# A change to a kernel

A Trainium2 kernel in Tile for eight cores. Each change is traced through the code before it is run; then its result is given, and at the end why.

## The inputs

From the reference program:

~~~python
kernel_name = 'mk_conv_preact_d2_conv_nchw32_r2_8fecf5'
~~~

The reference program's inputs, by name, type and shape, before any split over the cores:

~~~text
x: bfloat16 [8, 32, 192, 192]
L0_conv_w_off: bfloat16 [64, 32, 3, 3]
L0_conv_b_off: bfloat16 [64]
L0_conv_w_dcn: bfloat16 [32, 32, 3, 3]
L0_conv_b_dcn: bfloat16 [32]
L1_conv_w1: bfloat16 [32, 64]
L1_conv_b1: bfloat16 [64]
L1_conv_w2: bfloat16 [64, 288]
L1_conv_b2: bfloat16 [288]
~~~

## The kernel

This version passes the check below.

~~~python
import contextlib
import ml_dtypes
import numpy as np
from concourse import mybir
import concourse.bass as bass
from concourse.libnrt import PhysicalAddress, get_dma_mask_from_physical, logical_to_physical_core_id
BF = mybir.dt.bfloat16
F32 = mybir.dt.float32
A = mybir.AluOpType
AF = mybir.ActivationFunctionType
AX = mybir.AxisListType
BR = 25
W = 192
WP = 194
SHIFT = 92
CH = [(0, 5)] + [(5 + 4 * i, 4) for i in range(5)]
XG = [(2 * i, 2) for i in range(5)] + [(10, 1), (11, 1), (12, 1)]
ORDER = [5, 0, 1, 2, 3, 4]
SG = [(2 * i, 2) for i in range(10)] + [(20, 1), (21, 2), (23, 2)]
HW = W * W
def input_shard_spec():
    return {"x": (("core_a", "core_b"), None, None, None)}
def _const_tables():
    p = np.arange(128)
    ch = p % 32
    gm = (ch[:, None] // 2 == ch[None, :] // 2).astype(np.float32)
    cm = (ch[:, None] == ch[None, :]).astype(np.float32)
    ie = np.zeros((128, 2, 2, 2, 32), np.float32)
    for rt in range(2):
        for k in range(2):
            for c in range(32):
                for par in range(2):
                    ie[rt * 64 + k * 32 + c, par, k, par, c] = 1
    perm = np.zeros((128, 64), np.float32)
    for o in range(64):
        perm[o, (o % 2) * 32 + o // 2] = 1
    idn = np.zeros((128, 32), np.float32)
    for g in range(4):
        idn[g * 32:(g + 1) * 32] = np.eye(32)
    mk = np.zeros((128, 3, 2, 2, 32), np.float32)
    for rt in range(2):
        for pi in range(2):
            for c in range(32):
                for d in range(2):
                    for po in range(2):
                        rin = (-2 if d == 0 else 0) + pi
                        rout = -1 + po
                        kh = rin - rout + 1
                        if 0 <= kh < 3:
                            mk[rt * 64 + pi * 32 + c, kh, d, po, c] = 1
    cb = np.concatenate([a.reshape(128, -1) for a in (ie, perm, idn, mk)], axis=1).astype(ml_dtypes.bfloat16)
    cf = np.concatenate([gm, cm], axis=1)
    return cf, cb
def _core_tables():
    t = np.zeros((8, 128, 96), np.float32)
    p = np.arange(128)
    for pid in range(8):
        q = pid % 2
        pm = np.zeros((8, 2), np.float32)
        pm[(pid // 2) * 2:(pid // 2) * 2 + 2] = 1
        t[pid, :, 0:16] = pm.reshape(-1)
        m = np.zeros((128, 8, 2), np.float32)
        for pp in range(128):
            rt, par = pp // 64, (pp // 32) % 2
            for gi, (p0, n) in enumerate(XG):
                for k in range(2):
                    b = 2 * rt + k
                    own = []
                    for i in range(p0, p0 + n):
                        r = 2 * i + par
                        L = 25 * b + r
                        own.append(r < 25 and (L < 96 if q == 0 else L >= 4))
                    assert all(own) or not any(own)
                    m[pp, gi, k] = own[0]
        t[pid, :, 16:32] = m.reshape(128, 16)
        m = np.zeros((128, 13, 2), np.float32)
        mc = np.zeros((128, 13, 2), np.float32)
        for pp in range(128):
            b = pp // 32
            for gi, (r0, n) in enumerate(SG):
                own = [(25 * b + r < 96 if q == 0 else 25 * b + r >= 4) for r in range(r0, r0 + n)]
                assert all(own) or not any(own)
                m[pp, gi, :] = own[0]
                mc[pp, gi, :] = own[0] * n * 96
        t[pid, :, 32:58] = m.reshape(128, 26)
        t[pid, :, 58:84] = mc.reshape(128, 26)
    return t
def kernel(tc, ins, outs):
    nc = tc.nc
    x = ins["x"]
    out = outs[0]
    V, S, G, T = nc.vector, nc.scalar, nc.gpsimd, nc.tensor
    cf_np, cb_np = _const_tables()
    cf_d = nc.inline_tensor(cf_np, name="cf_tab")
    cb_d = nc.inline_tensor(cb_np, name="cb_tab")
    ct_d = nc.inline_tensor(_core_tables(), name="core_tab")
    NCB = cb_np.shape[1]
    land = nc.dram_tensor("land", [8, 32, W, W], BF)
    pid = nc.partition_id()
    R0 = (pid % 2) * SHIFT
    with contextlib.ExitStack() as es:
        const = es.enter_context(tc.tile_pool(name="const", bufs=1))
        big = es.enter_context(tc.tile_pool(name="big", bufs=1))
        big2 = es.enter_context(tc.tile_pool(name="big2", bufs=2))
        small = es.enter_context(tc.tile_pool(name="small", bufs=2))
        psO = es.enter_context(tc.tile_pool(name="psO", bufs=2, space=bass.MemoryType.PSUM))
        psS = es.enter_context(tc.tile_pool(name="psS", bufs=1, space=bass.MemoryType.PSUM))
        psC = es.enter_context(tc.tile_pool(name="psC", bufs=1, space=bass.MemoryType.PSUM))
        setup_cm = tc.tile_pool(name="setup", bufs=1)
        setup = setup_cm.__enter__()
        def psum_small():
            return psC.tile([128, 2, 512], F32, name="psc")
        xe_t = []
        def load_xe(w):
            xe = big2.tile([128, 27, W], BF, name="xe")
            xe_t.append(xe)
            for (lo, hi) in ((-1, 14), (14, 26)):
                for b in range(4):
                    a0, a1 = max(lo, 0 if b == 0 else lo), (min(hi, 25) if b == 3 else hi)
                    nc.sync.dma_start(out=xe[b * 32:(b + 1) * 32, a0 + 1:a1 + 1, :], in_=x[w][:, bass.ds(R0 + 25 * b + a0, a1 - a0), :])
        XC = {}
        for ci, (r0, n) in enumerate(CH):
            for w in range(2):
                if ci == 5 or w == 0:
                    XC[w, ci] = big.tile([128, 4, n, WP], BF, name="xc%d_%d" % (ci, w))
                else:
                    XC[w, ci] = XC[0, ci]
        def load_xw(w, ci):
            r0, n = CH[ci]
            t = XC[w, ci]
            for b in range(4):
                for d in range(3):
                    lo, hi = r0, r0 + n
                    if d == 0 and b == 0 and lo == 0:
                        lo = 1
                    if d == 2 and b == 3 and hi == 25:
                        hi = 24
                    nc.sync.dma_start(out=t[d * 32:(d + 1) * 32, b, lo - r0:hi - r0, 1:193],
                                      in_=x[w][:, bass.ds(R0 + 25 * b + lo + d - 1, hi - lo), :])
        load_xe(0)
        ct = const.tile([128, 96], F32, name="ct")
        nc.sync.dma_start(out=ct[:], in_=ct_d[bass.ds(nc.sync.partition_id(), 1)].rearrange("a p f -> (a p) f"))
        cf = const.tile([128, 256], F32, name="cf")
        nc.sync.dma_start(out=cf[:], in_=cf_d[:, :])
        cb = const.tile([128, NCB], BF, name="cb")
        nc.sync.dma_start(out=cb[:], in_=cb_d[:, :])
        wn_o = setup.tile([64, 288], BF, name="wn_o")
        nc.sync.dma_start(out=wn_o[:], in_=ins["L0_conv_w_off"].rearrange("o c a b -> o (c a b)"))
        wn_d = setup.tile([32, 288], BF, name="wn_d")
        nc.sync.dma_start(out=wn_d[:], in_=ins["L0_conv_w_dcn"].rearrange("o c a b -> o (c a b)"))
        load_xw(0, 5)
        bb = setup.tile([32, 12], BF, name="bb")
        nc.sync.dma_start(out=bb[:, 0:2], in_=ins["L0_conv_b_off"].rearrange("(c t) -> c t", t=2))
        nc.sync.dma_start(out=bb[:, 2:3], in_=ins["L0_conv_b_dcn"].rearrange("(c t) -> c t", t=1))
        nc.sync.dma_start(out=bb[:, 3:12], in_=ins["L1_conv_b2"].rearrange("(c t) -> c t", t=9))
        w1b = setup.tile([32, 64], BF, name="w1b")
        nc.sync.dma_start(out=w1b[:], in_=ins["L1_conv_w1"][:, :])
        w2b = setup.tile([64, 288], BF, name="w2b")
        nc.sync.dma_start(out=w2b[:], in_=ins["L1_conv_w2"][:, :])
        b1b = setup.tile([64, 1], BF, name="b1b")
        nc.sync.dma_start(out=b1b[:], in_=ins["L1_conv_b1"].rearrange("(p o) -> p o", o=1))
        load_xw(0, 0)
        load_xe(1)
        for ci in (1, 2, 3, 4):
            load_xw(0, ci)
        load_xw(1, 5)
        GM, CM = cf[:, 0:128], cf[:, 128:256]
        o = 0
        IE = cb[:, o:o + 256]; o += 256
        PERM = cb[0:64, o:o + 64]; o += 64
        IDN = cb[:, o:o + 32]; o += 32
        MK = cb[:, o:o + 384]; o += 384
        DXM = big.tile([128, 23, WP], BF, name="DXM")
        DXYM = big.tile([128, 22, WP], BF, name="DXYM")
        DYM = big.tile([128, 22, W], BF, name="DYM")
        D5 = [(big.tile([128, 6, WP], BF, name="DX5_%d" % w), big.tile([128, 5, WP], BF, name="DXY5_%d" % w),
               big.tile([128, 5, W], BF, name="DY5_%d" % w)) for w in range(2)]
        st_t = big.tile([128, 2, 14, WP], BF, name="S")
        x1_t = [big.tile([128, 2, 14, WP], BF, name="x1_%d" % w) for w in range(2)]
        ot = big.tile([128, 2, 2, 8, W], BF, name="ot")
        junk = big.tile([128, 9 * W], BF, name="junk")
        zt = const.tile([128, 200], BF, name="zt")
        b12 = const.tile([128, 12], F32, name="b12")
        b1f = const.tile([64, 1], F32, name="b1f")
        w1f = const.tile([32, 64], F32, name="w1f")
        w2f = const.tile([64, 9, 4, 32], BF, name="w2f")
        Wo0 = const.tile([96, 3, 64], BF, name="Wo0")
        Wd0 = const.tile([128, 2, 3, 64], BF, name="Wd0")
        msk = {"a": ct[:, 32:58].rearrange("p (g h) -> p g h", h=2), "ac": ct[:, 58:84].rearrange("p (g h) -> p g h", h=2)}
        M0, M5 = ct[:, 32:33], ct[:, 32 + 24:32 + 25]
        def act_sums(xe, a, i, r0, n):
            S.activation(out=junk[:, 0:n * W], in_=xe[:, r0 + 1:r0 + 1 + n, :].rearrange("p r w -> p (r w)"), func=AF.Identity, accum_out=a[:, 0, i:i + 1])
            S.activation(out=junk[:, 0:n * W], in_=xe[:, r0 + 1:r0 + 1 + n, :].rearrange("p r w -> p (r w)"), func=AF.Square, accum_out=a[:, 1, i:i + 1])
        MINE = []
        def stats_first(w):
            xe = xe_t[w]
            a = small.tile([128, 2, 4], F32, name="asum")
            mine = small.tile([128, 2], F32, name="mine")
            if w == 0:
                act_sums(xe, a, 0, 14, 7)
                act_sums(xe, a, 1, 21, 4)
                NG = 7
                st = small.tile([128, NG, 2, 3], F32, name="st")
                for gi, (r0, n) in enumerate(SG[:NG]):
                    V.bn_stats(st[:, gi, :, :].rearrange("p a b -> p (a b)"), xe[:, r0 + 1:r0 + 1 + n, :].rearrange("p r w -> p (r w)"))
                s1 = small.tile([128, 3, NG * 2], F32, name="s1")
                mk1, mkc = msk["a"][:, 0:NG], msk["ac"][:, 0:NG]
                sv = s1[:].rearrange("p a (g h) -> p a g h", h=2)
                V.tensor_tensor(out=sv[:, 0], in0=st[:, :, :, 1], in1=mkc, op=A.mult)
                V.tensor_tensor(out=sv[:, 1], in0=sv[:, 0], in1=st[:, :, :, 1], op=A.mult)
                V.tensor_tensor(out=sv[:, 2], in0=st[:, :, :, 2], in1=mk1, op=A.mult)
                V.tensor_tensor(out=s1[:, 1, :], in0=s1[:, 1, :], in1=s1[:, 2, :], op=A.add)
                V.tensor_reduce(out=mine[:], in_=s1[:, 0:2, :], axis=AX.X, op=A.add)
                V.tensor_tensor(out=mine[:], in0=mine[:], in1=a[:, :, 0], op=A.add)
                V.scalar_tensor_tensor(out=mine[:], in0=a[:, :, 1], scalar=M5, in1=mine[:], op0=A.mult, op1=A.add)
            else:
                for i, (r0, n) in enumerate(((0, 4), (4, 8), (12, 9), (21, 4))):
                    act_sums(xe, a, i, r0, n)
                    yield
                V.tensor_tensor(out=mine[:], in0=a[:, :, 1], in1=a[:, :, 2], op=A.add)
                V.scalar_tensor_tensor(out=mine[:], in0=a[:, :, 0], scalar=M0, in1=mine[:], op0=A.mult, op1=A.add)
                V.scalar_tensor_tensor(out=mine[:], in0=a[:, :, 3], scalar=M5, in1=mine[:], op0=A.mult, op1=A.add)
            MINE.append(mine)
        def edge_rows(w):
            xe = xe_t[w]
            S.copy(xe[0:32, 0, :], xe[0:32, 2, :])
            S.copy(xe[96:128, 26, :], xe[96:128, 24, :])
        def exchange(mine, nm):
            every = small.tile([128, 8, 2], F32, name="every" + nm, bufs=1)
            with tc.collective(replica_groups=[list(range(8))], shared_outs=[every[:]], sems=1) as cc:
                cc.remote_dma_broadcast_einops(every[:], mine[:], remote_sem=cc.sems[0], repeat="R p f -> S p R f")
                cc.wait_inc(cc.sems[0], 16, acquire=[every[:]])
            return every
        def total(every):
            tmp = small.tile([128, 8, 2], F32, name="ex_tmp")
            V.tensor_tensor(out=tmp[:], in0=every[:], in1=ct[:, 0:16].rearrange("p (r f) -> p r f", f=2), op=A.mult)
            tot = small.tile([128, 2], F32, name="ex_tot")
            V.tensor_reduce(out=tot[:], in_=tmp[:].rearrange("p r f -> p f r"), axis=AX.X, op=A.add)
            return tot
        I32 = mybir.dt.int32
        def moments(pg, n):
            me = small.tile([128, 2], F32, name="me")
            V.tensor_scalar(out=me[:], in0=pg, scalar1=1.0 / n, scalar2=None, op0=A.mult)
            nm2 = small.tile([128, 1], F32, name="nm2")
            V.scalar_tensor_tensor(out=nm2[:], in0=me[:, 0:1], scalar=me[:, 0:1], in1=me[:, 1:2], op0=A.mult, op1=A.subtract)
            var = small.tile([128, 1], F32, name="var")
            V.tensor_scalar(out=var[:], in0=nm2[:], scalar1=-1.0, scalar2=1e-5, op0=A.mult, op1=A.add)
            rstd = small.tile([128, 1], F32, name="rstd")
            V.tensor_scalar(out=rstd[:].bitcast(I32), in0=var[:].bitcast(I32), scalar1=1, scalar2=None, op0=A.logical_shift_right)
            V.tensor_scalar(out=rstd[:].bitcast(I32), in0=rstd[:].bitcast(I32), scalar1=-1, scalar2=0x5F3759DF, op0=A.mult, op1=A.add)
            nt = small.tile([128, 1], F32, name="nt")
            for _ in range(3):
                V.tensor_scalar(out=nt[:], in0=rstd[:], scalar1=var[:, 0:1], scalar2=rstd[:, 0:1], op0=A.mult, op1=A.mult)
                V.tensor_scalar(out=nt[:], in0=nt[:], scalar1=-0.5, scalar2=1.5, op0=A.mult, op1=A.add)
                V.tensor_scalar(out=rstd[:], in0=rstd[:], scalar1=nt[:, 0:1], scalar2=None, op0=A.mult)
            mb = small.tile([128, 1], BF, name="mb")
            S.copy(mb[:], me[:, 0:1])
            mf = small.tile([128, 1], F32, name="mf")
            S.copy(mf[:], mb[:])
            return me, rstd, mb, mf
        def fill(eng, dst, val, shape):
            p0, p1 = shape[0]
            f = shape[1]
            if f[0] == 2:
                src = zt[p0:p1, 0:f[1]]
            else:
                src = zt[p0:p1, 0:f[1] * f[2]].rearrange("p (a b) -> p a b", b=f[2])
            if eng is S:
                S.activation(out=dst, in_=src, func=AF.Identity, bias=val[p0:p1, 0:1], scale=1.0)
            else:
                eng.tensor_scalar(out=dst, in0=src, scalar1=val[p0:p1, 0:1], scalar2=None, op0=A.add)
        NORM = {}
        def fold_first(w, tot):
            pg = psum_small()
            T.matmul(pg[:, 0, 0:2], lhsT=GM, rhs=tot[:], start=True, stop=True)
            yield
            me, rstd, mb, mf = moments(pg[:, 0, 0:2], 2.0 * HW)
            Wo = small.tile([96, 3, 64], BF, name="Wo")
            V.tensor_scalar(out=Wo[:], in0=Wo0[:], scalar1=rstd[0:96, 0:1], scalar2=None, op0=A.mult)
            Wd = small.tile([128, 2, 3, 64], BF, name="Wd")
            V.tensor_scalar(out=Wd[:], in0=Wd0[:], scalar1=rstd[:, 0:1], scalar2=None, op0=A.mult)
            yield
            pb = psum_small()
            for b in range(4):
                for xy in range(2):
                    for kw in range(3):
                        T.matmul(pb[b * 32:(b + 1) * 32, 0, xy:xy + 1], lhsT=Wo[:, kw, xy * 32:(xy + 1) * 32], rhs=mb[0:96, :], start=kw == 0, stop=kw == 2)
            for rt in range(2):
                for i in range(6):
                    T.matmul(pb[rt * 64:(rt + 1) * 64, 1, 0:1], lhsT=Wd[0:64, i // 3, i % 3, :], rhs=mb[0:64, :], start=i == 0, stop=i == 5)
            yield
            bo = small.tile([128, 2], F32, name="bo")
            V.tensor_tensor(out=bo[:], in0=b12[:, 0:2], in1=pb[:, 0, 0:2], op=A.subtract)
            V.tensor_scalar(out=bo[:], in0=bo[:], scalar1=0.5, scalar2=None, op0=A.mult)
            bd = small.tile([128, 1], F32, name="bd")
            V.tensor_tensor(out=bd[:], in0=b12[:, 2:3], in1=pb[:, 1, 0:1], op=A.subtract)
            NORM[w] = (Wo, Wd, bo, bd, mf)
        def pads_x(w, ci):
            mf = NORM[w][4]
            r0, n = CH[ci]
            t = XC[w, ci]
            fill(G, t[0:96, :, :, 0:194:193].rearrange("p a b c -> p (a b) c"), mf, ((0, 96), (3, 4 * n, 2)))
            if ci == 0:
                fill(G, t[0:32, 0, 0, :], mf, ((0, 32), (2, WP)))
            if ci == 5:
                fill(G, t[64:96, 3, n - 1, :], mf, ((64, 96), (2, WP)))
        def pads_s(w):
            mf = NORM[w][4]
            fill(G, st_t[:, :, :, 0:194:193].rearrange("p a b c -> p (a b) c"), mf, ((0, 128), (3, 28, 2)))
        def dtiles(w, ci):
            if ci == 5:
                dx, dxy, dy = D5[w]
                return dx, dxy, dy, 20, 21
            return DXM, DXYM, DYM, -1, 0
        def diffs(w, ci, E):
            r0, n = CH[ci]
            dx, dxy, dy, bx, by = dtiles(w, ci)
            xe = xe_t[w]
            lo = {0: -1, 5: 20}.get(ci, r0 + 1)
            lo2 = {0: 0, 5: 21}.get(ci, r0 + 1)
            hi = r0 + n + 1
            E.tensor_tensor(out=dx[:, lo - bx:hi - bx, 2:193], in0=xe[:, lo + 1:hi + 1, 0:191], in1=xe[:, lo + 1:hi + 1, 1:192], op=A.subtract)
            E.tensor_scalar(out=dx[:, lo - bx:hi - bx, 1:194:192], in0=dx[:, lo - bx:hi - bx, 2:193:190], scalar1=-1.0, scalar2=None, op0=A.mult)
            E.tensor_tensor(out=dxy[:, lo2 - by:hi - by, 1:194], in0=dx[:, lo2 - 1 - bx:hi - 1 - bx, 1:194], in1=dx[:, lo2 - bx:hi - bx, 1:194], op=A.subtract)
            E.tensor_tensor(out=dy[:, lo2 - by:hi - by, :], in0=xe[:, lo2:hi, :], in1=xe[:, lo2 + 1:hi + 1, :], op=A.subtract)
        def offsets(w, ci):
            Wo, Wd, bo, bd, mf = NORM[w]
            r0, n = CH[ci]
            th = [chk.tile([128, 2, 5 * W], BF, name="P2", bufs=3), chk.tile([128, 2, 5 * W], BF, name="Y2", bufs=3)]
            t = XC[w, ci]
            for xy in range(2):
                for (a0, m) in ([(0, 4)] if n == 4 else [(0, 1), (1, 4)]):
                    po = psO.tile([128, 2, 512], F32, name="po")
                    for h0 in range(0, m, 2):
                        hn = min(2, m - h0)
                        for kw in range(3):
                            for b in range(4):
                                T.matmul(po[b * 32:(b + 1) * 32, h0 // 2, 0:hn * W], lhsT=Wo[:, kw, xy * 32:(xy + 1) * 32],
                                         rhs=t[0:96, b, a0 + h0:a0 + h0 + hn, kw:kw + W], start=kw == 0, stop=kw == 2)
                    o0 = a0 * W
                    if m == 1:
                        S.activation(out=th[xy][:, 0, o0:o0 + W], in_=po[:, 0, 0:W], func=AF.Tanh, bias=bo[:, xy:xy + 1], scale=0.5)
                    else:
                        S.activation(out=th[xy][:, 0, o0:o0 + 4 * W].rearrange("p (a b) -> p a b", a=2), in_=po[:, :, 0:2 * W], func=AF.Tanh, bias=bo[:, xy:xy + 1], scale=0.5)
            return th
        def v3(ap):
            return ap.rearrange("p (r w) -> p r w", w=W)
        def sample(w, ci, th):
            r0, n = CH[ci]
            N = n * W
            dx, dxy, dy, bx, by = dtiles(w, ci)
            rx, ry = r0 - bx, r0 - by
            P2, Y2 = th
            for D2 in th:
                V.tensor_scalar(out=D2[:, 1, 0:N], in0=D2[:, 0, 0:N], scalar1=0.5, scalar2=0.0, op0=A.mult, op1=A.min)
                V.tensor_scalar(out=D2[:, 0, 0:N], in0=D2[:, 0, 0:N], scalar1=0.5, scalar2=0.0, op0=A.mult, op1=A.max)
            g = chk.tile([128, 2, 2, 5 * W], BF, name="g", bufs=1)
            for rs in range(2):
                for s in range(2):
                    V.tensor_tensor(out=v3(g[:, rs, s, 0:N]), in0=v3(P2[:, s, 0:N]), in1=dxy[:, ry + rs:ry + rs + n, 1 + s:193 + s], op=A.mult)
            yield
            V.tensor_tensor(out=g[:, :, 0, 0:N], in0=g[:, :, 0, 0:N], in1=g[:, :, 1, 0:N], op=A.add)
            for rs in range(2):
                V.tensor_tensor(out=g[:, rs, 0, 0:N], in0=g[:, rs, 0, 0:N], in1=dy[:, ry + rs:ry + rs + n, :].rearrange("p r w -> p (r w)"), op=A.add)
            a = chk.tile([128, 2, 5 * W], BF, name="a", bufs=1)
            for s in range(2):
                V.tensor_tensor(out=v3(a[:, s, 0:N]), in0=v3(P2[:, s, 0:N]), in1=dx[:, rx:rx + n, 1 + s:193 + s], op=A.mult)
            b = chk.tile([128, 2, 5 * W], BF, name="b", bufs=1)
            V.tensor_tensor(out=b[:, :, 0:N], in0=g[:, :, 0, 0:N], in1=Y2[:, :, 0:N], op=A.mult)
            yield a, b
        def gather(w, ci, a, b):
            xe = xe_t[w]
            r0, n = CH[ci]
            groups = [(r0, 0, 2 * ci + 1)] if ci else [(-1, -1, 0), (1, 1, 1)]
            for (ro, l0, pr) in groups:
                ps = psS.tile([128, 2, 512], F32, name="pss")
                single = ro < 0
                cols = W if single else 2 * W
                terms = [None, a[:, 0], a[:, 1], b[:, 0], b[:, 1]]
                pars = (0,) if single else (0, 1)
                seq = [(t, par) for t in terms for par in pars]
                for si, (t, par) in enumerate(seq):
                    for rt in range(2):
                        sl = slice(rt * 64, (rt + 1) * 64)
                        lr = l0 + (1 - par)
                        if t is None:
                            gr = ro + (1 - par) + 1
                            rhs = xe[sl, gr:gr + (1 if single else 3):(1 if single else 2), :]
                        else:
                            rhs = t[sl, :].rearrange("p (r w) -> p r w", w=W)[:, lr:lr + (1 if single else 3):(1 if single else 2), :]
                        T.matmul(ps[:, rt, 0:cols], lhsT=IE[sl, par * 128:(par + 1) * 128], rhs=rhs, start=si == 0, stop=si == len(seq) - 1)
                if single:
                    S.copy(st_t[:, :, 0, 1:193], ps[:, :, 0:W])
                else:
                    S.copy(st_t[:, :, pr:pr + 2, 1:193], ps[:, :, 0:2 * W].rearrange("p a (r w) -> p a r w", w=W))
        def halos(w):
            mf = NORM[w][4]
            cp = S.copy
            cp(st_t[32:64, :, 13, 1:193], st_t[64:96, :, 0, 1:193])
            cp(st_t[96:128, 0, 13, 1:193], st_t[0:32, 1, 0, 1:193])
            cp(st_t[0:32, :, 13, 1:193], st_t[96:128, :, 1, 1:193])
            cp(st_t[64:96, 0, 13, 1:193], st_t[32:64, 1, 1, 1:193])
            fill(S, st_t[64:128, 1, 13, :], mf, ((64, 128), (2, WP)))
            cp(st_t[96:128, :, 0, 1:193], st_t[0:32, :, 12, 1:193])
            cp(st_t[32:64, 1, 0, 1:193], st_t[64:96, 0, 12, 1:193])
            fill(S, st_t[32:64, 0, 0, :], mf, ((32, 64), (2, WP)))
        ACC = {}
        def conv2(w, gi):
            Wo, Wd, bo, bd, mf = NORM[w]
            x1 = x1_t[w]
            acc = ACC[w]
            p0, n = XG[gi]
            pc = psC.tile([128, 2, 512], F32, name="psc")
            t = XC[w, min(p0 // 2, 5)]
            q0 = CH[min(p0 // 2, 5)][0]
            for par in ((1, 0) if p0 == 12 else (0,)):
                for k in (1, 0):
                    for rt in range(2):
                        b = 2 * rt + k
                        if p0 < 12:
                            for pr in range(2):
                                sl = 2 * p0 + pr + 1 - q0
                                T.matmul(pc[rt * 64 + pr * 32:rt * 64 + pr * 32 + 32, k, 0:n * W], lhsT=IDN[0:32, :], rhs=t[0:32, b, sl:sl + 2 * n - 1:2, 1:193], start=True, stop=False)
                        else:
                            g = 32 + 32 * par
                            T.matmul(pc[rt * 64 + par * 32:rt * 64 + par * 32 + 32, k, 0:W], lhsT=IDN[g:g + 32, :], rhs=t[g:g + 32, b, 24 - q0, 1:193], start=True, stop=False)
            for d in range(2):
                for kw in range(3):
                    for k in range(2):
                        for rt in range(2):
                            T.matmul(pc[rt * 64:(rt + 1) * 64, k, 0:n * W], lhsT=Wd[k * 64:(k + 1) * 64, d, kw, :],
                                     rhs=st_t[k * 64:(k + 1) * 64, rt, p0 + d:p0 + d + n, kw:kw + W], start=False, stop=d == 1 and kw == 2)
            for ks in ([slice(0, 2)] if 1 <= gi <= 4 else [slice(0, 1), slice(1, 2)]):
                nk, k = ks.stop - ks.start, ks.start
                S.activation(out=x1[:, ks, p0 + 1:p0 + 1 + n, 1:193], in_=pc[:, ks, 0:n * W].rearrange("p k (r w) -> p k r w", w=W), func=AF.Identity, bias=bd[:, 0:1], scale=1.0, accum_out=acc[:, 0, gi, k:k + 1])
                S.activation(out=junk[:, 0:nk * n * W].rearrange("p (k f) -> p k f", k=nk), in_=pc[:, ks, 0:n * W], func=AF.Square, bias=bd[:, 0:1], scale=1.0, accum_out=acc[:, 1, gi, k:k + 1])
        AFTER = {5: [6], 0: [0, 7], 1: [1], 2: [2], 3: [3], 4: [4, 5]}
        KER = {}
        CC = []
        every_b = const.tile([128, 8, 2], F32, name="every_b")
        def dynamic(w):
            x1, acc = x1_t[w], ACC[w]
            m2 = small.tile([128, 2, 16], F32, name="m2")
            V.tensor_tensor(out=m2[:], in0=acc[:].rearrange("p s g k -> p s (g k)"), in1=ct[:, None, 16:32].broadcast_to([128, 2, 16]), op=A.mult)
            mine2 = small.tile([128, 2], F32, name="mine2")
            V.tensor_reduce(out=mine2[:], in_=m2[:], axis=AX.X, op=A.add)
            if w == 0:
                every = exchange(mine2, "b0")
            else:
                every = every_b
                CC[0].remote_dma_broadcast_einops(every[:], mine2[:], remote_sem=CC[0].sems[4], repeat="R p f -> S p R f")
                CC[0].wait_inc(CC[0].sems[4], 16, acquire=[every[:]])
            S.copy(x1[32:64, 1, 0, 1:193], x1[0:32, 0, 13, 1:193])
            S.copy(x1[96:128, 1, 0, 1:193], x1[64:96, 0, 13, 1:193])
            S.copy(x1[96:128, 0, 0, 1:193], x1[0:32, 1, 13, 1:193])
            yield
            tot = total(every)
            pg = psum_small()
            T.matmul(pg[:, 0, 0:2], lhsT=GM, rhs=tot[:], start=True, stop=True)
            T.matmul(pg[:, 0, 2:3], lhsT=CM, rhs=tot[:, 0:1], start=True, stop=True)
            yield
            chm = small.tile([128, 1], F32, name="chm")
            V.tensor_scalar(out=chm[:], in0=pg[:, 0, 2:3], scalar1=1.0 / HW, scalar2=None, op0=A.mult)
            me, rstd, mb, mf = moments(pg[:, 0, 0:2], 2.0 * HW)
            pooled = small.tile([128, 1], F32, name="pooled")
            V.tensor_scalar(out=pooled[:], in0=chm[:], scalar1=me[:, 0:1], scalar2=rstd[:, 0:1], op0=A.subtract, op1=A.mult)
            ph = psum_small()
            T.matmul(ph[0:64, 0, 0:1], lhsT=w1f[:], rhs=pooled[0:32, :], start=True, stop=True)
            fill(S, x1[:, :, :, 0:194:193].rearrange("p a b c -> p (a b) c"), mf, ((0, 128), (3, 28, 2)))
            fill(S, x1[32:64, 0, 0, :], mf, ((32, 64), (2, WP)))
            fill(S, x1[96:128, 1, 13, :], mf, ((96, 128), (2, WP)))
            yield
            hdn = small.tile([64, 1], BF, name="hdn")
            V.tensor_scalar(out=hdn[:], in0=ph[0:64, 0, 0:1], scalar1=b1f[:, 0:1], scalar2=0.0, op0=A.add, op1=A.max)
            pk = psum_small()
            for t in range(9):
                T.matmul(pk[:, 0, t:t + 1], lhsT=w2f[:, t, :, :].rearrange("h g c -> h (g c)"), rhs=hdn[:], start=True, stop=True)
            yield
            ks = small.tile([128, 9], F32, name="ks")
            V.tensor_tensor(out=ks[:], in0=pk[:, 0, 0:9], in1=b12[:, 3:12], op=A.add)
            V.tensor_scalar(out=ks[:], in0=ks[:], scalar1=rstd[:, 0:1], scalar2=None, op0=A.mult)
            ksum = small.tile([128, 1], F32, name="ksum")
            V.tensor_reduce(out=ksum[:], in_=ks[:], axis=AX.X, op=A.add)
            bw = small.tile([128, 1], F32, name="bw")
            V.tensor_scalar(out=bw[:], in0=ksum[:], scalar1=mf[:, 0:1], scalar2=-1.0, op0=A.mult, op1=A.mult)
            V.tensor_scalar(out=ks[:, 4:5], in0=ks[:, 4:5], scalar1=1.0, scalar2=None, op0=A.add)
            Ww = small.tile([128, 2, 3, 64], BF, name="Ww")
            MK3 = MK.rearrange("p (h d o) -> p h d o", h=3, d=2)
            tw = small.tile([128, 2, 64], F32, name="tw")
            for kw in range(3):
                V.tensor_scalar(out=tw[:], in0=MK3[:, 0], scalar1=ks[:, kw:kw + 1], scalar2=None, op0=A.mult)
                V.scalar_tensor_tensor(out=tw[:], in0=MK3[:, 1], scalar=ks[:, 3 + kw:4 + kw], in1=tw[:], op0=A.mult, op1=A.add)
                V.scalar_tensor_tensor(out=Ww[:, :, kw, :], in0=MK3[:, 2], scalar=ks[:, 6 + kw:7 + kw], in1=tw[:], op0=A.mult, op1=A.add)
            KER[w] = (Ww, bw)
        def depthwise(w, k, i0, eng):
            Ww, bw = KER[w]
            x1 = x1_t[w]
            for po in range(2):
                pc = psO.tile([128, 2, 512], F32, name="po")
                for d in range(2):
                    for kw in range(3):
                        for t in range(4):
                            for rt in range(2):
                                j = 3 * t + i0 + d
                                T.matmul(pc[t * 32:(t + 1) * 32, rt, 0:2 * W], lhsT=Ww[rt * 64:(rt + 1) * 64, d, kw, po * 32:(po + 1) * 32],
                                         rhs=x1[rt * 64:(rt + 1) * 64, k, j:j + 2, kw:kw + W], start=d == 0 and kw == 0, stop=d == 1 and kw == 2)
                ov = ot[:, k, :, 2 * i0 + po:2 * i0 + po + 3:2, :]
                iv = pc[:, :, 0:2 * W].rearrange("p a (r w) -> p a r w", w=W)
                if eng is S or po == 0:
                    S.activation(out=ov, in_=iv, func=AF.Identity, bias=bw[:, 0:1], scale=1.0)
                else:
                    V.tensor_scalar(out=ov, in0=iv, scalar1=bw[:, 0:1], scalar2=None, op0=A.add)
        def pieces(q, k):
            res = []
            for rt in range(2):
                b = 2 * rt + k
                for t in range(4):
                    lo, hi = 6 * t, 6 * t + (7 if t == 3 else 6)
                    if q == 0 and b == 3:
                        hi = min(hi, 21)
                    if q == 1 and b == 0:
                        lo = max(lo, 4)
                    if lo < hi:
                        res.append((b, t * 32, rt, lo, hi - lo, lo + 1 - 6 * t))
            return res
        def dst_of(base, img, q, pc):
            b, p0, rt, lo, n, sl = pc
            r = SHIFT * q + 25 * b + lo
            return base[img][:, r:r + n, :].rearrange("c r w -> c (r w)")
        def src_of(pc):
            b, p0, rt, lo, n, sl = pc
            return ot[p0:p0 + 32, b % 2, rt, sl:sl + n, :].rearrange("p r w -> p (r w)")
        def send(w, k):
            cc = CC[0]
            for arm in tc.SwitchCoreId([mybir.EngineType.Pool, mybir.EngineType.SP], n=128):
                rank = arm.logical % 8
                if rank != 0:
                    dp = logical_to_physical_core_id(arm.logical - rank, arm.node_id_4, trn_type="TRN2")
                    pa = PhysicalAddress.from_phys(dp, node_id=arm.node_id_4)
                    mask = get_dma_mask_from_physical(arm.pa.phys, dp)
                    for pcx in pieces(rank % 2, k):
                        cc.remote_dma(dst_of(land, 2 * (rank // 2) + w, rank % 2, pcx), src_of(pcx), remote_sem=cc.sems[2 * w + k], pid=pa.pnc, routing_id=pa.rid, dma_engine_mask=mask)
                else:
                    cc.wait_entry_barrier(synchronizes=[land[:]])
                    for pcx in pieces(0, k):
                        nc.sync.dma_start(out=dst_of(out, w, 0, pcx), in_=src_of(pcx))
        def store(w, k):
            cc = CC[0]
            for arm in tc.SwitchCoreId([mybir.EngineType.Pool, mybir.EngineType.SP], n=128):
                rank = arm.logical % 8
                if rank == 0:
                    tot_inc = 0
                    for r in range(1, 8):
                        sp = logical_to_physical_core_id(arm.logical + r, arm.node_id_4, trn_type="TRN2")
                        tot_inc += bin(get_dma_mask_from_physical(sp, arm.pa.phys)).count("1") * len(pieces(r % 2, k))
                    cc.wait_inc(cc.sems[2 * w + k], tot_inc, acquire=[land[:]])
                    for r in range(1, 8):
                        im, q = 2 * (r // 2) + w, r % 2
                        for b in (k, 2 + k):
                            lo, hi = (4 if q == 1 and b == 0 else 0), (21 if q == 0 and b == 3 else 25)
                            r0 = SHIFT * q + 25 * b
                            nc.sync.dma_start(out=out[im][:, r0 + lo:r0 + hi, :], in_=land[im][:, r0 + lo:r0 + hi, :])
        ET = mybir.EngineType
        with tc.manual_schedule(engines={ET.PE, ET.Activation, ET.DVE, ET.Pool}):
            V.memset(zt[:], 0.0)
            S.activation(out=junk[:, 0:8], in_=zt[:, 0:8], func=AF.Tanh)
            G.memset(Wd0[:], 0.0)
            for _ in stats_first(0):
                pass
            mine = MINE[0]
            edge_rows(0)
            every = exchange(mine, "a0")
            for w in range(2):
                ACC[w] = small.tile([128, 2, 8, 2], F32, name="acc")
                G.memset(ACC[w][:], 0.0)
                G.memset(x1_t[w][0:32, :, 0, :], 0.0)
                G.memset(x1_t[w][64:96, :, 0, :], 0.0)
            diffs(0, 5, V)
            b12b = setup.tile([32, 12], F32, name="b12b")
            G.tensor_copy(b12b[:], bb[:])
            G.tensor_copy(b1f[:], b1b[:])
            G.tensor_copy(w1f[:], w1b[:])
            for g in range(4):
                G.tensor_copy(w2f[:, :, g, :], w2b[:].rearrange("h (c t) -> h t c", t=9))
            won = setup.tile([64, 9, 32], BF, name="won")
            S.copy(won[:], wn_o[:].rearrange("o (c t) -> o t c", t=9))
            wdn = setup.tile([32, 9, 4, 32], BF, name="wdn")
            for g in range(4):
                S.copy(wdn[:, :, g, :], wn_d[:].rearrange("o (c t) -> o t c", t=9))
            pw = psO.tile([128, 2, 512], F32, name="po")
            for kh in range(3):
                for kw in range(3):
                    T.matmul(pw[kh * 32:(kh + 1) * 32, 0, kw * 64:(kw + 1) * 64], lhsT=won[:, kh * 3 + kw, :], rhs=PERM, start=True, stop=True)
            S.copy(Wo0[:], pw[0:96, 0, 0:192].rearrange("p (k o) -> p k o", k=3))
            pw2 = psO.tile([128, 2, 512], F32, name="po")
            for t in range(9):
                T.matmul(pw2[:, 0, t * 32:(t + 1) * 32], lhsT=wdn[:, t, :, :].rearrange("o g c -> o (g c)"), rhs=IDN[0:32, :], start=True, stop=True)
            WT = pw2[:, 0, 0:288].rearrange("p (a b o) -> p a b o", a=3, b=3)
            for g in range(4):
                for (pin, d, po, kh) in ((0, 0, 0, 1), (0, 0, 1, 0), (1, 0, 0, 0), (0, 1, 1, 2), (1, 1, 0, 2), (1, 1, 1, 1)):
                    if pin == g % 2:
                        S.copy(Wd0[g * 32:(g + 1) * 32, d, :, po * 32:(po + 1) * 32], WT[g * 32:(g + 1) * 32, kh, :, :])
            pbb = psO.tile([128, 2, 512], F32, name="po")
            T.matmul(pbb[:, 0, 0:12], lhsT=CM[0:32, :], rhs=b12b[:], start=True, stop=True)
            S.copy(b12[:], pbb[:, 0, 0:12])
            setup_cm.__exit__(None, None, None)
            chk = es.enter_context(tc.tile_pool(name="chk", bufs=2))
            diffs(0, 0, G)
            tot = total(every)
            for _ in fold_first(0, tot):
                pass
            pads_x(0, 5)
            pads_x(0, 0)
            pads_s(0)
            for ci in (1, 2, 3, 4):
                diffs(0, ci, G)
                pads_x(0, ci)
            steps = [(w, ci) for w in range(2) for ci in ORDER]
            ths = {}
            for st_ in steps[:2]:
                ths[st_] = offsets(*st_)
            def norm_b():
                yield from stats_first(1)
                every = exchange(MINE[1], "a1")
                diffs(1, 5, G)
                yield
                tot = total(every)
                for _ in fold_first(1, tot):
                    pass
                pads_x(1, 5)
            def tail_a():
                d = dynamic(0)
                next(d)
                yield
                next(d)
                next(d)
                yield
                next(d)
                yield
                for _ in d:
                    pass
                yield
                es.enter_context(open_cc())
                depthwise(0, 0, 0, S)
                yield
                depthwise(0, 0, 2, S)
                send(0, 0)
                yield
                depthwise(0, 1, 0, S)
                yield
                depthwise(0, 1, 2, S)
                send(0, 1)
                yield
                store(0, 0)
                store(0, 1)
            @contextlib.contextmanager
            def open_cc():
                with tc.collective(replica_groups=[list(range(8))], shared_outs=[land[:], every_b[:]], sems=5) as cc:
                    CC.append(cc)
                    yield
            side, pend = [], []
            def slot():
                for g in list(side):
                    try:
                        next(g)
                        break
                    except StopIteration:
                        side.remove(g)
            for i, (w, ci) in enumerate(steps):
                if i == 1:
                    side.append(norm_b())
                    edge_rows(1)
                if i == 6:
                    pads_s(1)
                sm = sample(w, ci, ths[w, ci])
                next(sm)
                slot()
                if i + 2 < len(steps):
                    nw, nci = steps[i + 2]
                    ths[nw, nci] = offsets(nw, nci)
                if i >= 1:
                    pw_, pci = steps[i - 1]
                    for gi in AFTER[pci]:
                        conv2(pw_, gi)
                    if pw_ == 0 and pci != 5:
                        load_xw(1, pci)
                a, b = next(sm)
                gather(w, ci, a, b)
                if 2 <= i <= 6:
                    diffs(1, ORDER[i - 1], G)
                    if i > 2:
                        pend.append(ORDER[i - 2])
                if i == 7:
                    pend.append(4)
                if ci == 0:
                    halos(w)
                if i == 6:
                    side.append(tail_a())
                slot()
                while pend and 1 in NORM:
                    pads_x(1, pend.pop(0))
            for gi in AFTER[steps[-1][1]]:
                conv2(1, gi)
            for g in side:
                for _ in g:
                    pass
            for _ in dynamic(1):
                pass
            for k in range(2):
                depthwise(1, k, 0, V)
                depthwise(1, k, 2, V)
                send(1, k)
            for k in range(2):
                store(1, k)
~~~

## The check

Each version is built for the chip and then run in the instruction-level simulator with its race detector on. The run must end, and the outputs must be finite and agree with the reference within bounds. A version can fail by a data race, a semaphore race, a deadlock, NaN or inf, wrong values, a read of memory that it has not written, or a refusal by the build. The simulator fills memory that was never written with NaN and refuses most reads of bytes that still belong to an earlier tile. Tile gives a tile its slot at its first write; tiles of one tag take their slots in the order in which the code first writes them, while other ready work may be reordered; a deadlock over slots is found when the kernel is built.

## Change 1, to the kernel above

~~~diff
--- before.py
+++ after.py
@@ -194,7 +194,7 @@
         MINE = []
         def stats_first(w):
             xe = xe_t[w]
-            a = small.tile([128, 2, 4], F32, name="asum")
+            a = small.tile([128, 2, 5], F32, name="asum")
             mine = small.tile([128, 2], F32, name="mine")
             if w == 0:
                 act_sums(xe, a, 0, 14, 7)
@@ -214,17 +214,18 @@
                 V.tensor_tensor(out=mine[:], in0=mine[:], in1=a[:, :, 0], op=A.add)
                 V.scalar_tensor_tensor(out=mine[:], in0=a[:, :, 1], scalar=M5, in1=mine[:], op0=A.mult, op1=A.add)
             else:
-                for i, (r0, n) in enumerate(((0, 4), (4, 8), (12, 9), (21, 4))):
+                for i, (r0, n) in enumerate(((0, 4), (21, 4), (4, 6), (10, 6), (16, 5))):
                     act_sums(xe, a, i, r0, n)
                     yield
-                V.tensor_tensor(out=mine[:], in0=a[:, :, 1], in1=a[:, :, 2], op=A.add)
+                yield
+                V.tensor_reduce(out=mine[:], in_=a[:, :, 2:5], axis=AX.X, op=A.add)
                 V.scalar_tensor_tensor(out=mine[:], in0=a[:, :, 0], scalar=M0, in1=mine[:], op0=A.mult, op1=A.add)
-                V.scalar_tensor_tensor(out=mine[:], in0=a[:, :, 3], scalar=M5, in1=mine[:], op0=A.mult, op1=A.add)
+                V.scalar_tensor_tensor(out=mine[:], in0=a[:, :, 1], scalar=M5, in1=mine[:], op0=A.mult, op1=A.add)
             MINE.append(mine)
-        def edge_rows(w):
+        def edge_rows(w, cp):
             xe = xe_t[w]
-            S.copy(xe[0:32, 0, :], xe[0:32, 2, :])
-            S.copy(xe[96:128, 26, :], xe[96:128, 24, :])
+            cp(xe[0:32, 0, :], xe[0:32, 2, :])
+            cp(xe[96:128, 26, :], xe[96:128, 24, :])
         def exchange(mine, nm):
             every = small.tile([128, 8, 2], F32, name="every" + nm, bufs=1)
             with tc.collective(replica_groups=[list(range(8))], shared_outs=[every[:]], sems=1) as cc:
@@ -295,15 +296,15 @@
             bd = small.tile([128, 1], F32, name="bd")
             V.tensor_tensor(out=bd[:], in0=b12[:, 2:3], in1=pb[:, 1, 0:1], op=A.subtract)
             NORM[w] = (Wo, Wd, bo, bd, mf)
-        def pads_x(w, ci):
+        def pads_x(w, ci, E=G):
             mf = NORM[w][4]
             r0, n = CH[ci]
             t = XC[w, ci]
-            fill(G, t[0:96, :, :, 0:194:193].rearrange("p a b c -> p (a b) c"), mf, ((0, 96), (3, 4 * n, 2)))
+            fill(E, t[0:96, :, :, 0:194:193].rearrange("p a b c -> p (a b) c"), mf, ((0, 96), (3, 4 * n, 2)))
             if ci == 0:
-                fill(G, t[0:32, 0, 0, :], mf, ((0, 32), (2, WP)))
+                fill(E, t[0:32, 0, 0, :], mf, ((0, 32), (2, WP)))
             if ci == 5:
-                fill(G, t[64:96, 3, n - 1, :], mf, ((64, 96), (2, WP)))
+                fill(E, t[64:96, 3, n - 1, :], mf, ((64, 96), (2, WP)))
         def pads_s(w):
             mf = NORM[w][4]
             fill(G, st_t[:, :, :, 0:194:193].rearrange("p a b c -> p (a b) c"), mf, ((0, 128), (3, 28, 2)))
@@ -405,12 +406,12 @@
             cp(st_t[32:64, 1, 0, 1:193], st_t[64:96, 0, 12, 1:193])
             fill(S, st_t[32:64, 0, 0, :], mf, ((32, 64), (2, WP)))
         ACC = {}
-        def conv2(w, gi):
+        def conv2(w, gi, pool=None):
             Wo, Wd, bo, bd, mf = NORM[w]
             x1 = x1_t[w]
             acc = ACC[w]
             p0, n = XG[gi]
-            pc = psC.tile([128, 2, 512], F32, name="psc")
+            pc = psC.tile([128, 2, 512], F32, name="psc") if pool is None else psO.tile([128, 2, 512], F32, name="po")
             t = XC[w, min(p0 // 2, 5)]
             q0 = CH[min(p0 // 2, 5)][0]
             for par in ((1, 0) if p0 == 12 else (0,)):
@@ -568,7 +569,7 @@
             for _ in stats_first(0):
                 pass
             mine = MINE[0]
-            edge_rows(0)
+            edge_rows(0, S.copy)
             every = exchange(mine, "a0")
             for w in range(2):
                 ACC[w] = small.tile([128, 2, 8, 2], F32, name="acc")
@@ -576,12 +577,8 @@
                 G.memset(x1_t[w][0:32, :, 0, :], 0.0)
                 G.memset(x1_t[w][64:96, :, 0, :], 0.0)
             diffs(0, 5, V)
+            diffs(0, 0, V)
             b12b = setup.tile([32, 12], F32, name="b12b")
-            G.tensor_copy(b12b[:], bb[:])
-            G.tensor_copy(b1f[:], b1b[:])
-            G.tensor_copy(w1f[:], w1b[:])
-            for g in range(4):
-                G.tensor_copy(w2f[:, :, g, :], w2b[:].rearrange("h (c t) -> h t c", t=9))
             won = setup.tile([64, 9, 32], BF, name="won")
             S.copy(won[:], wn_o[:].rearrange("o (c t) -> o t c", t=9))
             wdn = setup.tile([32, 9, 4, 32], BF, name="wdn")
@@ -600,21 +597,31 @@
                 for (pin, d, po, kh) in ((0, 0, 0, 1), (0, 0, 1, 0), (1, 0, 0, 0), (0, 1, 1, 2), (1, 1, 0, 2), (1, 1, 1, 1)):
                     if pin == g % 2:
                         S.copy(Wd0[g * 32:(g + 1) * 32, d, :, po * 32:(po + 1) * 32], WT[g * 32:(g + 1) * 32, kh, :, :])
+            S.copy(b12b[:], bb[:])
+            S.copy(b1f[:], b1b[:])
+            S.copy(w1f[:], w1b[:])
+            tot = total(every)
+            ff = fold_first(0, tot)
+            next(ff)
             pbb = psO.tile([128, 2, 512], F32, name="po")
             T.matmul(pbb[:, 0, 0:12], lhsT=CM[0:32, :], rhs=b12b[:], start=True, stop=True)
             S.copy(b12[:], pbb[:, 0, 0:12])
+            for _ in ff:
+                pass
+            pads_x(0, 5, S)
+            pads_x(0, 0, S)
+            for g in range(4):
+                G.tensor_copy(w2f[:, :, g, :], w2b[:].rearrange("h (c t) -> h t c", t=9))
             setup_cm.__exit__(None, None, None)
             chk = es.enter_context(tc.tile_pool(name="chk", bufs=2))
-            diffs(0, 0, G)
-            tot = total(every)
-            for _ in fold_first(0, tot):
-                pass
-            pads_x(0, 5)
-            pads_x(0, 0)
+            diffs(0, 1, G)
+            pads_x(0, 1)
             pads_s(0)
-            for ci in (1, 2, 3, 4):
+            for ci in (2, 3, 4):
                 diffs(0, ci, G)
                 pads_x(0, ci)
+            edge_rows(1, G.tensor_copy)
+            diffs(1, 5, G)
             steps = [(w, ci) for w in range(2) for ci in ORDER]
             ths = {}
             for st_ in steps[:2]:
@@ -622,23 +629,14 @@
             def norm_b():
                 yield from stats_first(1)
                 every = exchange(MINE[1], "a1")
-                diffs(1, 5, G)
                 yield
                 tot = total(every)
                 for _ in fold_first(1, tot):
                     pass
                 pads_x(1, 5)
             def tail_a():
-                d = dynamic(0)
-                next(d)
-                yield
-                next(d)
-                next(d)
-                yield
-                next(d)
-                yield
-                for _ in d:
-                    pass
+                for _ in dynamic(0):
+                    yield
                 yield
                 es.enter_context(open_cc())
                 depthwise(0, 0, 0, S)
@@ -667,9 +665,8 @@
                     except StopIteration:
                         side.remove(g)
             for i, (w, ci) in enumerate(steps):
-                if i == 1:
+                if i == 0:
                     side.append(norm_b())
-                    edge_rows(1)
                 if i == 6:
                     pads_s(1)
                 sm = sample(w, ci, ths[w, ci])
@@ -680,7 +677,7 @@
                     ths[nw, nci] = offsets(nw, nci)
                 if i >= 1:
                     pw_, pci = steps[i - 1]
-                    for gi in AFTER[pci]:
+                    for gi in AFTER[pci] if i != 6 else []:
                         conv2(pw_, gi)
                     if pw_ == 0 and pci != 5:
                         load_xw(1, pci)
@@ -694,13 +691,16 @@
                     pend.append(4)
                 if ci == 0:
                     halos(w)
+                if i == 5:
+                    for gi in AFTER[ci]:
+                        conv2(w, gi, psO)
                 if i == 6:
                     side.append(tail_a())
                 slot()
                 while pend and 1 in NORM:
                     pads_x(1, pend.pop(0))
             for gi in AFTER[steps[-1][1]]:
-                conv2(1, gi)
+                conv2(1, gi, psO)
             for g in side:
                 for _ in g:
                     pass
~~~

### Trace

1. The hunks in order.
 - `stats_first`: `asum` grows to [128,2,5]; image 1 gets five row groups, one extra `yield` and a `tensor_reduce`.
 - `edge_rows` takes a copy function.
 - `pads_x` takes an engine.
 - `conv2` can use tag `po` in `psO`.
 - Setup: `diffs(0, 0)` moves to V; the `b12b`, `b1f`, `w1f` copies move to S; `total` and the first part of `fold_first` come before `pbb`; the `w2f` copies come later.
 - `edge_rows(1)` and `diffs(1, 5)` move to Pool before the steps.
 - `norm_b` starts at i=0; `tail_a` yields at each `dynamic` yield.
 - `conv2(0, 4)` and `conv2(0, 5)` move from i=6 to the end of i=5, in `psO`; the last two of image 1 use `psO` also.

2. Statistics. Groups (0,4), (21,4), (4,6), (10,6), (16,5) cover rows 0-3, 21-24, 4-9, 10-15, 16-20: all 25 once. Column 0 goes with `M0` (SG group 0), column 1 with `M5` (group 12), and columns 2:5 are reduced over the last axis to [128,2], the shape of `mine`. All five columns are written by `accum_out` before the reduce. `junk` holds 9 rows and the largest group is 6 (7 for image 0). Image 0 touches only columns 0 and 1, both written. Growth is 8 bytes per partition per buffer before padding.

3. Is NORM[1] set before its first use? `offsets(1, 5)` is called at i=4 after the first slot. `norm_b` now has six yields in `stats_first`, then one after the exchange; the eighth resumption does `fold_first` and `pads_x(1, 5)`. Steps 0 to 3 give eight slots, so it finishes at the end of i=3. `pads_s(1)` at i=6 is later still.

4. Edge rows of image 1. Pool copies `xe[0:32, 2]` to row 0 and `xe[96:128, 24]` to row 26, in SBUF, which Pool may access. `diffs(1, 5, G)` follows and reads `xe[:, 21:27]`, row 26 included: written. The quadrant 96-127 of row 26 is copied and read by the same Q7 cores, and Tile still emits the dependency. D5[1] belongs to image 1 alone, so early writing destroys nothing. `act_sums` reads rows 1 to 25 only.

5. Diffs of image 0. V writes DXM rows -1..5 from `xe[:, 0:7]`, after S wrote row 0 in `edge_rows(0, S.copy)`. `diffs(0, 1, G)` then reads DX row 5 (`lo2 - 1` = 5), which V wrote; that cross-engine read is a tracked tile dependency. The V operands are those already legal for `diffs(0, 5, V)`.

6. Setup order: can it cycle? T: `pw`, `pw2`, `pg`, `pbb`, then `pb`. `pg` needs `tot` on V, behind two diffs and the a0 exchange; the exchange needs `mine`, earlier on V. `pbb` is the third `po` tile and needs `pw` freed, by the Wo0 copy, earlier on S. S copies `b12` after `pbb`, then does `mb` and `mf` from `moments`; V needs `b12` only for `bo`, after `pb`. `pb` waits for `pg`'s reader on V in `moments`, which needs nothing later from S. Every edge points backward in program order. `b12b` is filled on S before the `pbb` matmul, `b1f` and `w1f` before `dynamic`, and `b12` before `bo`.

7. Setup memory. The `w2f` copies on Pool read `w2b` before `setup_cm.__exit__`; chk tiles reusing those bytes are written by S afterwards, with Tile's release dependency. Pool's preceding work needs no chk tile, so there is no cycle.

8. Pads on S. `fill` takes the activation branch with `zt` as a 3-D view: 40 elements for n=5, 32 for n=4, 194 for a row, within 200. Starts at partitions 0 and 64 match between `dst`, `zt` and bias. `mf` comes from the same engine earlier with a tracked dependency.

9. `conv2` at i=5. XG[4]=(8,2) reads st_t rows 8..10; XG[5]=(10,1) rows 10 and 11. Gather of ci=4 just wrote rows 9 and 10; row 8 came from ci=3 and row 11 from ci=5. Inputs XC[0,4] and XC[0,5] are intact, since `load_xw(1, 4)` still comes at i=6. Columns 0 and 193 hold image 0's pads, as `pads_s(1)` now follows. At i=6 the list is empty, so nothing is doubled. The `po` tile is drained by S at once, and [128,2,512] F32 has the same two banks; psO+psS+psC remain 4+2+2 = 8.

10. `dynamic(0)` in finer pieces with one `psc` slot. Segment 1 runs at the end of i=6, segment 2 (`pg`) at i=7's first slot. Then `conv2(1, 6)` on T waits for `pg`'s readers, `chm` and `me`, on V at the end of i=7. Is V stuck behind T? Between them V has only the second half of sample 7, which uses `th` from i=5 and the `a`, `b` slots freed by gather 6, earlier on T. V reaches `chm`, so T resumes. Next, `ph` is read at i=8's first slot with no conv2 between. `pk` is held over `conv2(1, 0)` and `conv2(1, 7)`; V reaches `ks` after sample 8, whose slots are freed by gather 7, already ahead on T. No cycle.

11. Rotating names `me`, `rstd`, `mf` have two slots and four uses. The third use, in segment 3, takes image 0's slot; its last `mf` readers, `pads_s(0)`, `pads_x(0, 4)` and `halos(0)`, are past. `dynamic(1)` takes image 1's slot after `halos(1)` and `pads_x(1, 4)` at i=7.

12. Tail. Depthwise pieces run at i=9 and 10, stores at i=11's first slot. The rank 0 wait is for sends that every core issues earlier in its own program, and the collective is still opened before `dynamic(1)` uses `sems[4]`. No later Pool pads are needed by the last offsets.

13. Weighing. The riskiest new access is `pg` held across `conv2(1, 6)` in the single `psc` slot; `chm` on V, with only sample work before it, closes it. The next is the moved conv2, whose rows are all gathered by the end of i=5. No fault remains, so a pass is forecast, with residual doubt over builder scheduling.

Verdict before the run: it passes the check (chance of passing: 87 in 100).

### Result

The version passed the check.

## Why change 1 passed

A near version read memory that it had not written, or went out of bounds:

~~~text
concourse.bass_interp.WorkerFailure: Worker process crashed during simulation: 1 (exit code 1), 2 (exit code 1), 3 (exit code 1), 4 (exit code 1), 5 (exit code 1), 6 (exit code 1), 7 (exit code 1), 8 (exit code 1)
Worker 1 raised RuntimeError: Attempt to read data for sbuf tensor xe_187 (id: 23) accessed memory that's partially uninitialized
(The other workers' errors are in this exception's `raised`, and on stderr.)
~~~

From that version to this one:

~~~diff
--- before.py
+++ after.py
@@ -223,8 +223,8 @@
                 V.scalar_tensor_tensor(out=mine[:], in0=a[:, :, 1], scalar=M5, in1=mine[:], op0=A.mult, op1=A.add)
             MINE.append(mine)
-        def edge_rows(w):
+        def edge_rows(w, cp):
             xe = xe_t[w]
-            S.copy(xe[0:32, 0, :], xe[0:32, 2, :])
-            S.copy(xe[96:128, 26, :], xe[96:128, 24, :])
+            cp(xe[0:32, 0, :], xe[0:32, 2, :])
+            cp(xe[96:128, 26, :], xe[96:128, 24, :])
         def exchange(mine, nm):
             every = small.tile([128, 8, 2], F32, name="every" + nm, bufs=1)
@@ -570,5 +570,5 @@
                 pass
             mine = MINE[0]
-            edge_rows(0)
+            edge_rows(0, S.copy)
             every = exchange(mine, "a0")
             for w in range(2):
@@ -621,4 +621,5 @@
                 diffs(0, ci, G)
                 pads_x(0, ci)
+            edge_rows(1, G.tensor_copy)
             diffs(1, 5, G)
             steps = [(w, ci) for w in range(2) for ci in ORDER]
@@ -667,6 +668,4 @@
                 if i == 0:
                     side.append(norm_b())
-                if i == 1:
-                    edge_rows(1)
                 if i == 6:
                     pads_s(1)
~~~

The easiest place to break was the early `diffs(1, 5, G)`. For `ci` 5, `lo` is 20 and `hi` is 26, so its first instruction reads `xe[:, 21:27]`, row index 26 included. In `load_xe` block 3 is cut by `min(hi, 25)`, so the DMAs fill partitions 96-127 only up to index 25. Index 26 there is written by `edge_rows` alone.

The rule, from the code and the simulator's refusal, is that this write must come earlier in the program than the read: a dependency on a later write cannot serve an earlier read. `edge_rows(1, G.tensor_copy)` now stands immediately before `diffs(1, 5, G)`.

The near version had the same early diff but left `edge_rows(1)` under `if i == 1:`. All eight workers crashed; the one error printed, worker 1's, is a read of `xe_187`, "partially uninitialized". The message names the tensor, not the instruction; of the reads of image 1's `xe` before `if i == 1:`, only the `dx` and `dy` subtracts of `diffs(1, 5, G)` take index 26, and the `dx` one comes first.

In the kernel before the change, `diffs(1, 5, G)` sat in `norm_b` behind `stats_first(1)`, and `edge_rows(1)` ran at i=1 before any slot advanced that generator.

The trace in hindsight. The forecast was right. Step 4 decided it: row 26 is read, and written just before.

False there: "copied and read by the same Q7 cores". The copy starts at partition 96, so cores 0 and 1 write 96-127; the subtract starts at 0, so cores 6 and 7 read them. Safety needs a completion wait; Tile's promise of all semaphores supports one, but its emission is not printed, and the chip was not run.

Step 6, "only for `bo`": `bd` also reads `b12`, and later `ks`.

Step 7, "written by S": of the `chk` tiles S writes only `P2` and `Y2` first, and V writes `g`, `a` and `b`; which of them reuse those bytes is not printed. Step 8, "as a 3-D view": the row fills have `f[0] == 2` and take `zt` as a 2-D view.

Step 12, "sends that every core issues": rank 0 sends nothing; ranks 1 to 7 do, and `wait_inc` itself holds no engine.

The pass settles steps 10 and 13's slot-cycle doubt for the build. Step 13 ranked `pg` above row 26.

To carry over. When a read is moved earlier in a Tile kernel, list the rows that the DMA loads leave out and check that the instruction filling them moved ahead too. When that fill and the read are both on Pool with different start partitions, do not count on the same cores to order them.
